# A change to a kernel

A Trainium2 kernel in Tile for eight cores. Each change is traced through the code before it is run; then its result is given, and at the end why.

## The inputs

From the reference program:

~~~python
kernel_name = 'mk_perceiver_d1_seqx_r8_e53472'
~~~

The reference program's inputs, by name, type and shape, before any split over the cores:

~~~text
x: bfloat16 [32, 64, 128]
ctx_1024: bfloat16 [32, 1601, 128]
L0_xattn_Wq: bfloat16 [128, 128]
L0_xattn_bq: bfloat16 [128]
L0_xattn_Wk: bfloat16 [128, 128]
L0_xattn_bk: bfloat16 [128]
L0_xattn_Wv: bfloat16 [128, 128]
L0_xattn_bv: bfloat16 [128]
L0_xattn_Wo: bfloat16 [128, 128]
L0_attn_w_qkv: bfloat16 [128, 384]
L0_attn_b_qkv: bfloat16 [384]
L0_attn_a_q: bfloat16 [8, 16]
L0_attn_b_q: bfloat16 [16, 8]
L0_attn_a_v: bfloat16 [8, 16]
L0_attn_b_v: bfloat16 [16, 8]
L0_attn_w_proj: bfloat16 [128, 128]
L0_attn_b_proj: bfloat16 [128]
L0_ffn_gate_w: bfloat16 [8, 128]
L0_ffn_w1: bfloat16 [8, 512, 128]
L0_ffn_w2: bfloat16 [8, 128, 512]
L0_ffn_w3: bfloat16 [8, 512, 128]
~~~

## The kernel

This version passes the check below.

~~~python
import concourse.bass as bass
from concourse import mybir
from concourse.kernels.custom_comms.mesh import tile_mesh_allgather_device
F32 = mybir.dt.float32
BF = mybir.dt.bfloat16
AF = mybir.ActivationFunctionType
ALU = mybir.AluOpType
AX = mybir.AxisListType
B, N, E, H, M = 4, 64, 128, 16, 1601
SCALE = 8 ** -0.5
SHIFT = -60.0
KAPQ, KAPK = 6.5, 8.0
SHARD = ("core_a", "core_b", "hbm")
def input_shard_spec():
    return {"x": (SHARD, None, None), "ctx_1024": (SHARD, None, None)}
def bc(ap, axis, n):
    return ap.unsqueeze(axis).broadcast_to([*ap.shape[:axis], n, *ap.shape[axis:]])
class K:
    def __init__(self, tc, ins, outs):
        self.tc, self.nc, self.ins, self.outs = tc, tc.nc, ins, outs
        self.uid = 0
    def sb(self, shape, dt, name, tag=None, bufs=None):
        kw = {}
        if bufs:
            kw["bufs"] = bufs
        return self.pool.tile(shape, dt, name=name, tag=tag or name, **kw)
    def pkv(self, shape, dt=F32):
        return self.psk.tile(shape, dt, name="pk", tag="pk")
    def pm(self, shape, dt=F32, g=0):
        if g:
            return self.pss.tile(shape, dt, name="s", tag="s")
        return self.psm.tile(shape, dt, name="pm", tag="pm")
    def load(self):
        nc, ins = self.nc, self.ins
        nc.scalar.preload_act_table_set("exp_and_others")
        self.ctxT = [self.sb([128, M], BF, f"ctxT{b}") for b in range(B)]
        self.xin = self.sb([128, 2, E], BF, "xin")
        self.wnat = self.sb([128, 4, E], BF, "wnat")
        self.rows = self.sb([16, E], BF, "rows")
        self.wqkv = self.sb([128, 384], BF, "wqkv")
        self.wproj = self.sb([128, E], BF, "wproj")
        self.bproj = self.sb([1, E], BF, "bproj")
        self.w1T = self.sb([128, 4096], BF, "w1T")
        self.w3T = self.sb([128, 4096], BF, "w3T")
        self.w2T = self.sb([128, 4, 1024], BF, "w2T")
        def ctx(b, lo, hi):
            nc.sync.dma_start_transpose(out=self.ctxT[b][:, lo:hi], in_=ins["ctx_1024"][b][lo:hi, :])
        def wl(q, i, k):
            q.dma_start(out=self.wnat[:, i, :], in_=ins["L0_xattn_" + k][:, :])
        nc.scalar.dma_start(out=self.xin[:], in_=ins["x"].rearrange("(g b) n d -> (b n) g d", b=2))
        ctx(0, 0, 512)
        wl(nc.scalar, 0, "Wk")
        wl(nc.scalar, 1, "Wq")
        wl(nc.scalar, 2, "Wv")
        ctx(0, 512, 1600)
        g = nc.gpsimd
        self.consts0()
        g.dma_start(out=self.rows[0:4, :], in_=ins["ctx_1024"][:, 1600, :])
        row = lambda n, lo, hi, at: g.dma_start(out=self.rows[at : at + (hi - lo) // 128, :], in_=ins[n][lo:hi].rearrange("(o d) -> o d", d=128))
        row("L0_xattn_bq", 0, 128, 4)
        self.consts1()
        row("L0_xattn_bv", 0, 128, 5)
        row("L0_attn_b_qkv", 0, 128, 6)
        row("L0_attn_b_qkv", 256, 384, 7)
        g.dma_start(out=self.rows[8:16, :], in_=ins["L0_ffn_gate_w"][:, :])
        wl(g, 3, "Wo")
        g.dma_start(out=self.wqkv[:], in_=ins["L0_attn_w_qkv"][:, :])
        g.dma_start(out=self.wproj[:], in_=ins["L0_attn_w_proj"][:, :])
        g.dma_start(out=self.bproj[:], in_=ins["L0_attn_b_proj"].rearrange("(o d) -> o d", o=1))
        self.lora = {}
        for k in ("q", "v"):
            a = self.sb([8, 16], BF, "la" + k)
            b_ = self.sb([16, 8], BF, "lb" + k)
            g.dma_start(out=a[:], in_=ins["L0_attn_a_" + k][:, :])
            g.dma_start(out=b_[:], in_=ins["L0_attn_b_" + k][:, :])
            self.lora[k] = (a, b_)
        for b in range(1, B):
            ctx(b, 0, 1600)
        nc.sync.dma_start_transpose(out=self.w1T[:], in_=ins["L0_ffn_w1"].rearrange("e h d -> (e h) d"))
        nc.sync.dma_start_transpose(out=self.w3T[:], in_=ins["L0_ffn_w3"].rearrange("e h d -> (e h) d"))
        nc.sync.dma_start_transpose(out=self.w2T[:], in_=ins["L0_ffn_w2"].rearrange("e d h -> (e d) h"))
    def consts0(self):
        g = self.nc.gpsimd
        self.half = self.sb([128, 1], F32, "half")
        g.memset(self.half[:], -0.5)
        self.ident = self.sb([128, 128], BF, "ident")
        g.memset(self.ident[:], 0.0)
        g.affine_select(out=self.ident[:], in_=self.ident[:], pattern=[[-1, 128]], base=0, channel_multiplier=1, compare_op=ALU.not_equal, fill=1.0)
        m16 = self.sb([128, 16], BF, "m16")
        g.memset(m16[:], 1.0)
        g.affine_select(out=m16[:], in_=m16[:], pattern=[[-8, 16]], base=0, channel_multiplier=1, compare_op=ALU.is_ge, fill=0.0)
        g.affine_select(out=m16[:], in_=m16[:], pattern=[[8, 16]], base=7, channel_multiplier=-1, compare_op=ALU.is_ge, fill=0.0)
        self.m16 = m16
    def consts1(self):
        g = self.nc.gpsimd
        self.ones = self.sb([1, 128], BF, "ones")
        g.memset(self.ones[:], 1.0)
        self.vaug = [self.sb([128, 13, 8, 17], BF, f"vaug{b}") for b in range(B)]
        for b in range(B):
            g.memset(self.vaug[b][:, :, :, 16:17], 1.0)
        self.v2aug = [self.sb([128, 8, 17], BF, f"v2aug{b}") for b in range(2)]
        for b in range(2):
            g.memset(self.v2aug[b][:, :, 16:17], 1.0)
    def masks(self):
        nc = self.nc
        m16 = self.m16
        self.par = self.sb([128, 2], F32, "par")
        nc.vector.tensor_reduce(out=self.par[:], in_=m16[:].rearrange("p (a b) -> p b a", b=2), axis=AX.X, op=ALU.add)
    def prep_w(self, i):
        nc = self.nc
        ps = self.pm([128, E], BF)
        nc.tensor.transpose(ps[:], self.wnat[:, i, :], self.ident[:])
        nc.vector.tensor_copy(self.wT[:, i, :], ps[:])
    def prep_rows(self):
        nc = self.nc
        ps = self.pm([128, 16], BF)
        nc.tensor.transpose(ps[:], self.rows[:], self.ident[0:16, 0:16])
        self.cols = self.sb([128, 16], BF, "cols")
        nc.vector.tensor_copy(self.cols[:], ps[:])
        self.gateT = self.cols[:, 8:16]
        self.biasf = self.sb([128, 4], F32, "biasf")
        nc.vector.tensor_copy(self.biasf[:], self.cols[:, 4:8])
        for b in range(B):
            nc.vector.tensor_copy(self.ctxT[b][:, 1600:1601], self.cols[:, b : b + 1])
    def prep2(self):
        nc = self.nc
        self.prep_w(3)
        yield
        self.wo2 = self.sb([128, 2, E], BF, "wo2")
        self.wp2 = self.sb([128, 2, E], BF, "wp2")
        for hh in range(2):
            nc.vector.tensor_scalar(out=self.wo2[:, hh, :], in0=self.wT[:, 3, :], scalar1=self.par[:, hh : hh + 1], scalar2=None, op0=ALU.mult)
            nc.vector.tensor_scalar(out=self.wp2[:, hh, :], in0=self.wproj[:], scalar1=self.par[:, hh : hh + 1], scalar2=None, op0=ALU.mult)
        yield
        i8 = self.ident[0:8, 0:8]
        r8 = self.sb([8, 16, 8], BF, "r8")
        nc.vector.tensor_copy(r8[:], bc(i8, 1, 16))
        self.wqv = self.sb([128, 2, E], BF, "wqv")
        self.bqv = self.sb([128, 2], BF, "bqv")
        self.bqf = self.sb([128, 2], F32, "bqf")
        for i, k in enumerate(("q", "v")):
            a, b_ = self.lora[k]
            bt = self.sb([16, 16, 8], BF, "bt" + k)
            nc.vector.tensor_copy(bt[:], bc(b_[:], 1, 16))
            yield
            ps = self.pm([16, 128])
            nc.tensor.matmul(ps[:], a[:], r8[:].rearrange("p a b -> p (a b)"), start=True, stop=True)
            aT = self.sb([16, 128], BF, "aT" + k)
            nc.vector.tensor_scalar(out=aT[:], in0=ps[:], scalar1=2.0, scalar2=None, op0=ALU.mult)
            yield
            ps2 = self.pm([128, 128])
            nc.tensor.matmul(ps2[:], aT[:], bt[:].rearrange("p a b -> p (a b)"), start=True, stop=True)
            m = self.sb([128, 16, 8], F32, "bdf" + k)
            nc.vector.tensor_tensor(out=m[:], in0=ps2[:].rearrange("p (a b) -> p a b", b=8), in1=bc(self.m16[:], 2, 8), op=ALU.mult)
            mb = self.sb([128, 128], BF, "bdm" + k)
            nc.vector.tensor_add(mb[:], m[:].rearrange("p a b -> p (a b)"), self.ident[:])
            wsl = self.wqkv[:, 0:128] if k == "q" else self.wqkv[:, 256:384]
            yield
            ps3 = self.pm([128, 128], BF)
            nc.tensor.transpose(ps3[:], wsl, self.ident[:])
            wt = self.sb([128, 128], BF, "wt" + k)
            nc.vector.tensor_copy(wt[:], ps3[:])
            yield
            ps4 = self.pm([128, 130])
            nc.tensor.matmul(ps4[:, 0:128], wt[:], mb[:], start=True, stop=True)
            nc.tensor.matmul(ps4[:, 128:129], mb[:], self.cols[:, 6 + i : 7 + i], start=True, stop=True)
            nc.vector.tensor_copy(self.wqv[:, i, :], ps4[:, 0:128])
            nc.vector.tensor_copy(self.bqv[:, i : i + 1], ps4[:, 128:129])
            nc.vector.tensor_copy(self.bqf[:, i : i + 1], ps4[:, 128:129])
            yield
        ps = self.pm([128, 2, E])
        nc.tensor.matmul(ps[:, 0, :], self.cols[:, 5:6].broadcast_to([128, 128]), self.wT[:, 3, :], start=True, stop=True)
        nc.tensor.matmul(ps[:, 1, :], self.bqv[:, 1:2].broadcast_to([128, 128]), self.wproj[:], start=True, stop=False)
        nc.tensor.matmul(ps[:, 1, :], self.ones[:], self.bproj[:], start=False, stop=True)
        self.crow = self.sb([128, 2, E], F32, "crow")
        nc.vector.tensor_copy(self.crow[:], ps[:])
        self.xc = self.sb([128, 2, E], F32, "xc")
        nc.gpsimd.tensor_tensor(self.xc[:], self.xin[:], bc(self.crow[:, 0, :], 1, 2), ALU.add)
        yield
    def layernorm(self, x, tag, g=0):
        nc = self.nc
        st = self.sb([128, 6], F32, "st" + tag, bufs=2)
        mv = self.sb([128, 2], F32, "mv" + tag, bufs=2)
        nc.vector.bn_stats(st[:], x)
        nc.vector.bn_aggr(mv[:], st[:])
        ve = self.sb([128, 1], F32, "ve" + tag, bufs=2)
        nc.vector.tensor_scalar(out=ve[:], in0=mv[:, 1:2], scalar1=1e-5, scalar2=None, op0=ALU.add)
        rs = self.sb([128, 1], F32, "rs" + tag, bufs=2)
        nc.gpsimd.tensor_tensor(rs[:], ve[:], self.half[:], ALU.pow)
        yield
        xn = self.sb([128, E], BF, "xn" + tag, bufs=2)
        nc.vector.tensor_scalar(out=xn[:], in0=x, scalar1=mv[:, 0:1], scalar2=rs[:, 0:1], op0=ALU.subtract, op1=ALU.mult)
        yield
        ps = self.pm([128, 128], BF, g)
        nc.tensor.transpose(ps[:], xn[:], self.ident[:])
        t = self.sb([128, 128], BF, "tp" + tag, bufs=2)
        nc.vector.tensor_copy(t[:], ps[:])
        yield
        return t
    def make_bd(self, qps, bias, tag, engines):
        nc = self.nc
        qc = self.sb([128, 128], BF, "qc" + tag, bufs=2)
        nc.vector.tensor_scalar(out=qc[:], in0=qps, scalar1=bias, scalar2=KAPQ, op0=ALU.add, op1=ALU.min)
        nc.vector.tensor_scalar(out=qc[:], in0=qc[:], scalar1=-KAPQ, scalar2=None, op0=ALU.max)
        out = []
        for bp, eng in enumerate(engines):
            bd = self.sb([128, 16, 64], BF, f"bd{tag}{bp}", bufs=2)
            q = qc[:, bp * 64 : bp * 64 + 64]
            for h0 in (0, 8):
                self.last_pool = eng.tensor_tensor(out=bd[:, h0 : h0 + 8], in0=bc(q, 1, 8), in1=bc(self.m16[:, h0 : h0 + 8], 2, 64), op=ALU.mult)
            out.append(bd)
        yield
        return out
    def q_pair(self, g):
        nc = self.nc
        xnT = yield from self.layernorm(self.xin[:, g, :], "a")
        ps = self.pm([128, 128])
        nc.tensor.matmul(ps[:], self.wT[:, 1, :], xnT[:], start=True, stop=True)
        self.bds[g] = yield from self.make_bd(ps[:], self.biasf[:, 0:1], "a", (nc.gpsimd if g else nc.vector, nc.gpsimd))
    def kv(self, b):
        nc = self.nc
        kt = self.kt[b] = self.sb([128, M], BF, f"kt{b}")
        for c0 in range(0, 13, 4):
            lo, hi = c0 * 128, min(M, c0 * 128 + 512)
            ps = self.pkv([128, 512])
            nc.tensor.matmul(ps[:, : hi - lo], self.wT[:, 0, :], self.ctxT[b][:, lo:hi], start=True, stop=True)
            nc.vector.tensor_scalar(out=kt[:, lo:hi], in0=ps[:, : hi - lo], scalar1=KAPK, scalar2=-KAPK, op0=ALU.min, op1=ALU.max)
            yield
            ps = self.pkv([128, 4, 8, 16])
            nch = min(4, 13 - c0)
            for j in range(nch):
                k0, k1 = (c0 + j) * 128, min(M, (c0 + j) * 128 + 128)
                nc.tensor.matmul(ps[: k1 - k0, j].rearrange("p a b -> p (a b)"), self.ctxT[b][:, k0:k1], self.wT[:, 2, :], start=True, stop=True)
            kp = 128 if nch == 4 else 65
            nc.vector.tensor_copy(self.vaug[b][:kp, c0 : c0 + nch, :, 0:16], ps[:kp, :nch])
            yield
    def scores(self, b, c):
        nc = self.nc
        k0, k1 = c * 128, min(M, c * 128 + 128)
        kp = k1 - k0
        bdf = self.bds[b // 2][b % 2][:].rearrange("p a n -> p (a n)")
        s = self.pss.tile([128, 1024], F32, name="s", tag="s")
        for i in range(2):
            nc.tensor.matmul(s[:kp, i * 512 : i * 512 + 512], self.kt[b][:, k0:k1], bdf[:, i * 512 : i * 512 + 512], start=True, stop=True)
        return s, kp
    def exp(self, s, kp):
        p = self.sb([128, 1024], BF, "p", bufs=6)
        self.nc.scalar.activation(p[:kp, :], s[:kp, :], AF.Exp, scale=SCALE, bias=SHIFT)
        return p
    def av(self, b, c, kp, p):
        if c == 0:
            self.po[b] = self.pso.tile([128, 8, 17], F32, name="po", tag="po")
        po = self.po[b]
        for hp in range(8):
            self.nc.tensor.matmul(po[:, hp, :], p[:kp, hp * 128 : hp * 128 + 128], self.vaug[b][:kp, c, hp, :], start=(c == 0 and hp == 0), stop=(c == 12 and hp == 7), skip_group_check=True)
    def normalise1(self, po, tag):
        nc = self.nc
        rd = self.sb([128, 8], F32, "rd" + tag, bufs=2)
        nc.vector.reciprocal(rd[:], po[:, :, 16])
        on = self.sb([128, 8, 16], BF, "on" + tag, bufs=2)
        nc.vector.tensor_tensor(out=on[:], in0=po[:, :, 0:16], in1=bc(rd[:], 2, 16), op=ALU.mult)
        return on
    def normalise2(self, on, tag, g=0):
        nc = self.nc
        ps = self.pkv([128, 128], BF) if tag == "x" else self.pm([128, 128], BF, g)
        nc.tensor.transpose(ps[:], on[:].rearrange("p a b -> p (a b)"), self.ident[:])
        t = self.sb([128, 128], BF, "ot" + tag, bufs=2)
        nc.vector.tensor_copy(t[:], ps[:])
        return t
    def project(self, ots, w2, g):
        nc = self.nc
        ps = self.pm([128, 128], F32, g)
        for bp in range(2):
            for hh in range(2):
                nc.tensor.matmul(ps[64 * bp : 64 * bp + 64, :], ots[bp][:, hh * 64 : hh * 64 + 64], w2[:, hh, :], start=(hh == 0), stop=(hh == 1))
        return ps
    def tail(self, g):
        nc = self.nc
        ps = self.project([self.ots[2 * g], self.ots[2 * g + 1]], self.wo2, g)
        x1 = self.sb([128, E], F32, "x1", bufs=2)
        nc.vector.tensor_add(x1[:], ps[:], self.xc[:, g, :])
        xnT = yield from self.layernorm(x1[:], "b", g)
        x1c = self.sb([128, E], F32, "x1c", bufs=2)
        nc.gpsimd.tensor_tensor(x1c[:], x1[:], self.crow[:, 1, :], ALU.add)
        ps = self.pm([128, 3, 128], F32, g)
        nc.tensor.matmul(ps[:, 0, :], self.wqv[:, 0, :], xnT[:], start=True, stop=True)
        nc.tensor.matmul(ps[:, 1, :], self.wqkv[:, 128:256], xnT[:], start=True, stop=True)
        nc.tensor.matmul(ps[:, 2, :], xnT[:], self.wqv[:, 1, :], start=True, stop=True)
        kc = self.sb([128, 128], BF, "kc", bufs=2)
        nc.vector.tensor_scalar(out=kc[:], in0=ps[:, 1, :], scalar1=KAPK, scalar2=-KAPK, op0=ALU.min, op1=ALU.max)
        bd = yield from self.make_bd(ps[:, 0, :], self.bqf[:, 0:1], "b", (nc.gpsimd, nc.gpsimd) if g == 0 else (nc.vector, nc.vector))
        if g == 0:
            self.hold = self.last_pool.ins
        va = self.v2aug[g]
        nc.vector.tensor_copy(va[:, :, 0:16], ps[:, 2, :].rearrange("p (a b) -> p a b", b=16))
        yield
        p = self.sb([128, 1024], BF, "p2", bufs=2)
        s = [self.pm([128, 512], F32, g) for i in range(2)]
        for i in range(2):
            for bp in range(2):
                nc.tensor.matmul(s[i][64 * bp : 64 * bp + 64, :], kc[:, bp * 64 : bp * 64 + 64], bd[bp][:, 8 * i : 8 * i + 8].rearrange("p a n -> p (a n)"), start=True, stop=True)
        for i in range(2):
            nc.scalar.activation(p[:, i * 512 : i * 512 + 512], s[i][:], AF.Exp, scale=SCALE, bias=SHIFT)
        if g:
            nc.scalar.preload_act_table_set("silu_and_others")
        yield
        ons = []
        for bp in range(2):
            po = self.pm([128, 8, 17], F32, g)
            for hp in range(8):
                nc.tensor.matmul(po[:, hp, :], p[64 * bp : 64 * bp + 64, hp * 128 : hp * 128 + 128], va[64 * bp : 64 * bp + 64, hp, :], start=(hp == 0), stop=(hp == 7), skip_group_check=True)
            ons.append(self.normalise1(po, "b"))
            yield
        ots = []
        for bp in range(2):
            ots.append(self.normalise2(ons[bp], "b", g))
        yield
        ps = self.project(ots, self.wp2, g)
        x2 = self.sb([128, E], F32, "x2", bufs=2)
        nc.vector.tensor_add(x2[:], ps[:], x1c[:])
        xT = yield from self.layernorm(x2[:], "c", g)
        ps = self.pm([128, 8], F32, g)
        nc.tensor.matmul(ps[:], xT[:], self.gateT, start=True, stop=True)
        sc = self.sb([128, 8], F32, "sc", bufs=2)
        nc.vector.tensor_copy(sc[:], ps[:])
        top = self.sb([128, 8], F32, "top", bufs=2)
        nc.vector.max(top[:], sc[:])
        mid = self.sb([128, 1], F32, "mid", bufs=2)
        nc.vector.tensor_scalar(out=mid[:], in0=top[:, 0:1], scalar1=top[:, 1:2], scalar2=-0.5, op0=ALU.add, op1=ALU.mult)
        yield
        ex = self.sb([128, 8], F32, "ex", bufs=2)
        nc.scalar.activation(ex[:], sc[:], AF.Tanh, bias=mid[:, 0:1])
        em = self.sb([128, 8], F32, "em", bufs=2)
        nc.vector.tensor_scalar(out=em[:], in0=sc[:], scalar1=top[:, 1:2], scalar2=(0.25 if g == 0 else 0.5), op0=ALU.is_ge, op1=ALU.mult)
        yield
        cw = self.sb([128, 8], F32, "cw", bufs=2)
        nc.vector.scalar_tensor_tensor(out=cw[:], in0=ex[:], scalar=1.0, in1=em[:], op0=ALU.add, op1=ALU.mult)
        self.moe_in[g] = (x2, xT, cw)
        yield
    def moe_down(self, g, e, hs):
        nc = self.nc
        py = self.pkv([128, 128])
        for c in range(4):
            nc.tensor.matmul(py[:], hs[c], self.w2T[:, c, e * 128 : e * 128 + 128], start=(c == 0), stop=(c == 3))
        x2, _, cw = self.moe_in[g]
        src = x2 if e == 0 else self.acc[g]
        dst = self.sb([128, E], F32, "acc", bufs=4) if e < 7 else None
        nc.vector.scalar_tensor_tensor(out=(dst[:] if dst else self.res[:, g, :]), in0=py[:], scalar=cw[:, e : e + 1], in1=src[:], op0=ALU.mult, op1=ALU.add)
        self.acc[g] = dst
    def up(self, g, e, cs, dst):
        for w, t in zip((self.w1T, self.w3T), dst):
            for i, c in enumerate(cs):
                self.nc.tensor.matmul(t[:, i * 128 : i * 128 + 128], w[:, e * 512 + c * 128 : e * 512 + c * 128 + 128], self.moe_in[g][1][:], start=True, stop=True)
    def moe_slow(self, g):
        nc = self.nc
        halves = [(e, k) for e in range(8) for k in range(2)]
        def up(e, k):
            t = self.pm([128, 2, 256])
            self.up(g, e, (2 * k, 2 * k + 1), (t[:, 0], t[:, 1]))
            return t
        cur = up(*halves[0])
        hs = []
        yield
        for i, (e, k) in enumerate(halves):
            th = self.sb([128, 256], BF, "th", bufs=2)
            nc.scalar.activation(th[:], cur[:, 0], AF.Tanh, scale=0.5)
            nxt = up(*halves[i + 1]) if i < 15 else None
            if k == 0 and e > 0:
                self.moe_down(g, e - 1, hs)
                hs = []
            yield
            u = self.sb([128, 256], BF, "u", bufs=2)
            nc.vector.scalar_tensor_tensor(out=u[:], in0=th[:], scalar=1.0, in1=cur[:, 0], op0=ALU.add, op1=ALU.mult)
            h = self.sb([128, 256], BF, "h", bufs=4)
            nc.vector.tensor_tensor(out=h[:], in0=u[:], in1=cur[:, 1], op=ALU.mult)
            hs += [h[:, 0:128], h[:, 128:256]]
            cur = nxt
        yield
        self.moe_down(g, 7, hs)
        yield
    def moe_fast(self, g):
        nc = self.nc
        def up(e):
            t = self.pss.tile([128, 1024], F32, name="s", tag="s")
            self.up(g, e, range(4), (t[:, 0:512], t[:, 512:1024]))
            return t
        cur = up(0)
        prev = None
        for e in range(8):
            nxt = up(e + 1) if e < 7 else None
            if prev:
                self.moe_down(g, e - 1, prev)
            u = self.sb([128, 512], BF, "uf", bufs=2)
            nc.scalar.activation(u[:], cur[:, 0:512], AF.Silu)
            h = self.sb([128, 512], BF, "hf", bufs=2)
            nc.vector.tensor_tensor(out=h[:], in0=u[:], in1=cur[:, 512:1024], op=ALU.mult)
            prev = [h[:, c * 128 : c * 128 + 128] for c in range(4)]
            cur = nxt
        self.moe_down(g, 7, prev)
    def finish_batch(self, b):
        on = self.normalise1(self.po[b], "x")
        yield
        self.ots[b] = self.normalise2(on, "x")
        yield
    def run(self):
        tc, nc = self.tc, self.nc
        with tc.sbuf_pool(name="sb", bufs=1) as self.pool, tc.psum_pool(name="pss", bufs=2) as self.pss, tc.psum_pool(name="pso", bufs=1) as self.pso, tc.psum_pool(name="psk", bufs=1) as self.psk, tc.psum_pool(name="psm", bufs=2) as self.psm:
            self.res = self.sb([128, 2, E], BF, "res")
            self.every = [self.sb([128, 8, E], BF, f"every{g}") for g in range(2)]
            self.wT = self.sb([128, 4, E], BF, "wT")
            self.kt, self.po, self.ots, self.bds, self.moe_in, self.acc = {}, {}, {}, {}, {}, {}
            with tc.manual_schedule():
                self.body()
            tc.hold_ready_signals([list(range(8))], self.hold)
            for g in range(2):
                tile_mesh_allgather_device(tc, self.every[g][:], self.res[:, g, :], "R p f -> S p R f", replica_groups=[list(range(8))])
                nc.sync.dma_start(out=self.outs[0].rearrange("(r g b) n d -> (b n) g r d", g=2, b=2)[:, g], in_=self.every[g][:])
    def body(self):
        self.load()
        self.masks()
        q0 = self.q_pair(0)
        next(q0)
        self.prep_w(0)
        next(q0)
        self.prep_w(1)
        next(q0)
        self.prep_rows()
        for _ in q0:
            pass
        kvg = (x for b in range(B) for x in self.kv(b))
        next(kvg)
        self.prep_w(2)
        next(kvg)
        self.done = set()
        def fillers():
            yield from self.prep2()
            yield from self.q_pair(1)
            while 1 not in self.done:
                yield
            yield from self.tail(0)
            self.fast_fill = False
            yield from self.moe_slow(0)
        self.fast_fill = True
        fg = fillers()
        chunks = [(b, c) for b in range(B) for c in range(13)]
        s = self.scores(*chunks[0])
        prev = None
        urgent = None
        for t, (b, c) in enumerate(chunks):
            p = self.exp(*s)
            cur = (b, c, s[1], p)
            if t + 1 < len(chunks):
                s = self.scores(*chunks[t + 1])
            if prev:
                self.av(*prev)
                if prev[1] == 12:
                    urgent = self.finish_batch(prev[0])
            prev = cur
            next(kvg, None)
            if urgent:
                try:
                    next(urgent)
                except StopIteration:
                    urgent = None
                    self.done.add(b - 1)
            for _ in range(2 if self.fast_fill else 1):
                next(fg, None)
        self.av(*prev)
        for _ in self.finish_batch(3):
            pass
        t1 = self.tail(1)
        while next(t1, 1) is None:
            next(fg, None)
        for _ in fg:
            pass
        self.moe_fast(1)
def kernel(tc, ins, outs):
    K(tc, ins, outs).run()
~~~

## The check

Each version is built for the chip and then run in the instruction-level simulator with its race detector on. The run must end, and the outputs must be finite and agree with the reference within bounds. A version can fail by a data race, a semaphore race, a deadlock, NaN or inf, wrong values, a read of memory that it has not written, or a refusal by the build. The simulator fills memory that was never written with NaN and refuses most reads of bytes that still belong to an earlier tile. Tile gives a tile its slot at its first write; tiles of one tag take their slots in the order in which the code first writes them, while other ready work may be reordered; a deadlock over slots is found when the kernel is built.

## Change 1, to the kernel above

~~~diff
--- before.py
+++ after.py
@@ -36,7 +36,8 @@
         self.ctxT = [self.sb([128, M], BF, f"ctxT{b}") for b in range(B)]
         self.xin = self.sb([128, 2, E], BF, "xin")
         self.wnat = self.sb([128, 4, E], BF, "wnat")
-        self.rows = self.sb([16, E], BF, "rows")
+        self.rowsA = self.sb([5, E], BF, "rowsA")
+        self.rowsB = self.sb([12, E], BF, "rowsB")
         self.wqkv = self.sb([128, 384], BF, "wqkv")
         self.wproj = self.sb([128, E], BF, "wproj")
         self.bproj = self.sb([1, E], BF, "bproj")
@@ -53,17 +54,21 @@
         wl(nc.scalar, 1, "Wq")
         wl(nc.scalar, 2, "Wv")
         ctx(0, 512, 1600)
+        nc.sync.dma_start(out=self.rowsA[0:4, :], in_=ins["ctx_1024"][:, 1600, :])
+        for b in range(1, B):
+            ctx(b, 0, 1600)
+        nc.sync.dma_start_transpose(out=self.w1T[:], in_=ins["L0_ffn_w1"].rearrange("e h d -> (e h) d"))
+        nc.sync.dma_start_transpose(out=self.w3T[:], in_=ins["L0_ffn_w3"].rearrange("e h d -> (e h) d"))
+        nc.sync.dma_start_transpose(out=self.w2T[:], in_=ins["L0_ffn_w2"].rearrange("e d h -> (e d) h"))
+        self.consts0()
+    def load2(self):
+        nc, ins = self.nc, self.ins
         g = nc.gpsimd
-        self.consts0()
-        g.dma_start(out=self.rows[0:4, :], in_=ins["ctx_1024"][:, 1600, :])
-        row = lambda n, lo, hi, at: g.dma_start(out=self.rows[at : at + (hi - lo) // 128, :], in_=ins[n][lo:hi].rearrange("(o d) -> o d", d=128))
-        row("L0_xattn_bq", 0, 128, 4)
-        self.consts1()
-        row("L0_xattn_bv", 0, 128, 5)
-        row("L0_attn_b_qkv", 0, 128, 6)
-        row("L0_attn_b_qkv", 256, 384, 7)
-        g.dma_start(out=self.rows[8:16, :], in_=ins["L0_ffn_gate_w"][:, :])
-        wl(g, 3, "Wo")
+        row = lambda n, lo, hi, at: g.dma_start(out=self.rowsB[at : at + (hi - lo) // 128, :], in_=ins[n][lo:hi].rearrange("(o d) -> o d", d=128))
+        g.dma_start(out=self.wnat[:, 3, :], in_=ins["L0_xattn_Wo"][:, :])
+        row("L0_xattn_bv", 0, 128, 0)
+        row("L0_attn_b_qkv", 0, 384, 1)
+        g.dma_start(out=self.rowsB[4:12, :], in_=ins["L0_ffn_gate_w"][:, :])
         g.dma_start(out=self.wqkv[:], in_=ins["L0_attn_w_qkv"][:, :])
         g.dma_start(out=self.wproj[:], in_=ins["L0_attn_w_proj"][:, :])
         g.dma_start(out=self.bproj[:], in_=ins["L0_attn_b_proj"].rearrange("(o d) -> o d", o=1))
@@ -74,13 +79,9 @@
             g.dma_start(out=a[:], in_=ins["L0_attn_a_" + k][:, :])
             g.dma_start(out=b_[:], in_=ins["L0_attn_b_" + k][:, :])
             self.lora[k] = (a, b_)
-        for b in range(1, B):
-            ctx(b, 0, 1600)
-        nc.sync.dma_start_transpose(out=self.w1T[:], in_=ins["L0_ffn_w1"].rearrange("e h d -> (e h) d"))
-        nc.sync.dma_start_transpose(out=self.w3T[:], in_=ins["L0_ffn_w3"].rearrange("e h d -> (e h) d"))
-        nc.sync.dma_start_transpose(out=self.w2T[:], in_=ins["L0_ffn_w2"].rearrange("e d h -> (e d) h"))
     def consts0(self):
         g = self.nc.gpsimd
+        g.dma_start(out=self.rowsA[4:5, :], in_=self.ins["L0_xattn_bq"].rearrange("(o d) -> o d", o=1))
         self.half = self.sb([128, 1], F32, "half")
         g.memset(self.half[:], -0.5)
         self.ident = self.sb([128, 128], BF, "ident")
@@ -92,18 +93,20 @@
         g.affine_select(out=m16[:], in_=m16[:], pattern=[[8, 16]], base=7, channel_multiplier=-1, compare_op=ALU.is_ge, fill=0.0)
         self.m16 = m16
     def consts1(self):
-        g = self.nc.gpsimd
+        v = self.nc.vector
+        self.vaug = [self.sb([128, 13, 8, 17], BF, f"vaug{b}") for b in range(B)]
+        self.v2aug = [self.sb([128, 8, 17], BF, f"v2aug{b}") for b in range(2)]
+        for t in self.vaug:
+            v.memset(t[:, :, :, 16:17], 1.0)
+        for t in self.v2aug:
+            v.memset(t[:, :, 16:17], 1.0)
         self.ones = self.sb([1, 128], BF, "ones")
-        g.memset(self.ones[:], 1.0)
-        self.vaug = [self.sb([128, 13, 8, 17], BF, f"vaug{b}") for b in range(B)]
-        for b in range(B):
-            g.memset(self.vaug[b][:, :, :, 16:17], 1.0)
-        self.v2aug = [self.sb([128, 8, 17], BF, f"v2aug{b}") for b in range(2)]
-        for b in range(2):
-            g.memset(self.v2aug[b][:, :, 16:17], 1.0)
+        v.memset(self.ones[:], 1.0)
     def masks(self):
         nc = self.nc
         m16 = self.m16
+        self.mask8 = self.sb([128, 8], BF, "mask8")
+        nc.vector.tensor_add(self.mask8[:], m16[:, 0:8], m16[:, 8:16])
         self.par = self.sb([128, 2], F32, "par")
         nc.vector.tensor_reduce(out=self.par[:], in_=m16[:].rearrange("p (a b) -> p b a", b=2), axis=AX.X, op=ALU.add)
     def prep_w(self, i):
@@ -113,19 +116,21 @@
         nc.vector.tensor_copy(self.wT[:, i, :], ps[:])
     def prep_rows(self):
         nc = self.nc
-        ps = self.pm([128, 16], BF)
-        nc.tensor.transpose(ps[:], self.rows[:], self.ident[0:16, 0:16])
-        self.cols = self.sb([128, 16], BF, "cols")
+        ps = self.pm([128, 5], BF)
+        nc.tensor.transpose(ps[:], self.rowsA[:], self.ident[0:5, 0:5])
+        self.colsA = self.sb([128, 5], BF, "colsA")
+        nc.vector.tensor_copy(self.colsA[:], ps[:])
+        self.bqf0 = self.sb([128, 1], F32, "bqf0")
+        nc.vector.tensor_copy(self.bqf0[:], self.colsA[:, 4:5])
+    def prep2(self):
+        nc = self.nc
+        self.prep_w(3)
+        yield
+        ps = self.pm([128, 12], BF)
+        nc.tensor.transpose(ps[:], self.rowsB[:], self.ident[0:12, 0:12])
+        self.cols = self.sb([128, 12], BF, "cols")
         nc.vector.tensor_copy(self.cols[:], ps[:])
-        self.gateT = self.cols[:, 8:16]
-        self.biasf = self.sb([128, 4], F32, "biasf")
-        nc.vector.tensor_copy(self.biasf[:], self.cols[:, 4:8])
-        for b in range(B):
-            nc.vector.tensor_copy(self.ctxT[b][:, 1600:1601], self.cols[:, b : b + 1])
-    def prep2(self):
-        nc = self.nc
-        self.prep_w(3)
-        yield
+        self.gateT = self.cols[:, 4:12]
         self.wo2 = self.sb([128, 2, E], BF, "wo2")
         self.wp2 = self.sb([128, 2, E], BF, "wp2")
         for hh in range(2):
@@ -163,13 +168,13 @@
             yield
             ps4 = self.pm([128, 130])
             nc.tensor.matmul(ps4[:, 0:128], wt[:], mb[:], start=True, stop=True)
-            nc.tensor.matmul(ps4[:, 128:129], mb[:], self.cols[:, 6 + i : 7 + i], start=True, stop=True)
+            nc.tensor.matmul(ps4[:, 128:129], mb[:], self.cols[:, 1 + 2 * i : 2 + 2 * i], start=True, stop=True)
             nc.vector.tensor_copy(self.wqv[:, i, :], ps4[:, 0:128])
             nc.vector.tensor_copy(self.bqv[:, i : i + 1], ps4[:, 128:129])
             nc.vector.tensor_copy(self.bqf[:, i : i + 1], ps4[:, 128:129])
             yield
         ps = self.pm([128, 2, E])
-        nc.tensor.matmul(ps[:, 0, :], self.cols[:, 5:6].broadcast_to([128, 128]), self.wT[:, 3, :], start=True, stop=True)
+        nc.tensor.matmul(ps[:, 0, :], self.cols[:, 0:1].broadcast_to([128, 128]), self.wT[:, 3, :], start=True, stop=True)
         nc.tensor.matmul(ps[:, 1, :], self.bqv[:, 1:2].broadcast_to([128, 128]), self.wproj[:], start=True, stop=False)
         nc.tensor.matmul(ps[:, 1, :], self.ones[:], self.bproj[:], start=False, stop=True)
         self.crow = self.sb([128, 2, E], F32, "crow")
@@ -197,31 +202,39 @@
         nc.vector.tensor_copy(t[:], ps[:])
         yield
         return t
-    def make_bd(self, qps, bias, tag, engines):
+    def clampq(self, qps, bias, tag):
         nc = self.nc
         qc = self.sb([128, 128], BF, "qc" + tag, bufs=2)
         nc.vector.tensor_scalar(out=qc[:], in0=qps, scalar1=bias, scalar2=KAPQ, op0=ALU.add, op1=ALU.min)
         nc.vector.tensor_scalar(out=qc[:], in0=qc[:], scalar1=-KAPQ, scalar2=None, op0=ALU.max)
-        out = []
-        for bp, eng in enumerate(engines):
-            bd = self.sb([128, 16, 64], BF, f"bd{tag}{bp}", bufs=2)
-            q = qc[:, bp * 64 : bp * 64 + 64]
-            for h0 in (0, 8):
-                self.last_pool = eng.tensor_tensor(out=bd[:, h0 : h0 + 8], in0=bc(q, 1, 8), in1=bc(self.m16[:, h0 : h0 + 8], 2, 64), op=ALU.mult)
-            out.append(bd)
-        yield
-        return out
+        return qc
+    def blockdiag(self, qc, bp, eng, tag, mask):
+        nh = mask.shape[1]
+        bd = self.sb([128, nh, 64], BF, f"bd{tag}{bp}", bufs=2)
+        q = qc[:, bp * 64 : bp * 64 + 64]
+        for h0 in range(0, nh, 8):
+            self.last_pool = eng.tensor_tensor(out=bd[:, h0 : h0 + 8], in0=bc(q, 1, 8), in1=bc(mask[:, h0 : h0 + 8], 2, 64), op=ALU.mult)
+        return bd
     def q_pair(self, g):
         nc = self.nc
         xnT = yield from self.layernorm(self.xin[:, g, :], "a")
         ps = self.pm([128, 128])
         nc.tensor.matmul(ps[:], self.wT[:, 1, :], xnT[:], start=True, stop=True)
-        self.bds[g] = yield from self.make_bd(ps[:], self.biasf[:, 0:1], "a", (nc.gpsimd if g else nc.vector, nc.gpsimd))
+        qc = self.clampq(ps[:], self.bqf0[:], "a")
+        yield
+        if g == 0:
+            self.bds[0] = self.blockdiag(qc, 0, nc.vector, "a", self.m16)
+            yield
+        else:
+            self.bds[2] = self.blockdiag(qc, 0, nc.gpsimd, "a", self.m16)
+        self.bds[2 * g + 1] = self.blockdiag(qc, 1, nc.gpsimd, "a", self.m16)
     def kv(self, b):
         nc = self.nc
         kt = self.kt[b] = self.sb([128, M], BF, f"kt{b}")
         for c0 in range(0, 13, 4):
             lo, hi = c0 * 128, min(M, c0 * 128 + 512)
+            if c0 == 8:
+                nc.vector.tensor_copy(self.ctxT[b][:, 1600:1601], self.colsA[:, b : b + 1])
             ps = self.pkv([128, 512])
             nc.tensor.matmul(ps[:, : hi - lo], self.wT[:, 0, :], self.ctxT[b][:, lo:hi], start=True, stop=True)
             nc.vector.tensor_scalar(out=kt[:, lo:hi], in0=ps[:, : hi - lo], scalar1=KAPK, scalar2=-KAPK, op0=ALU.min, op1=ALU.max)
@@ -238,7 +251,7 @@
         nc = self.nc
         k0, k1 = c * 128, min(M, c * 128 + 128)
         kp = k1 - k0
-        bdf = self.bds[b // 2][b % 2][:].rearrange("p a n -> p (a n)")
+        bdf = self.bds[b][:].rearrange("p a n -> p (a n)")
         s = self.pss.tile([128, 1024], F32, name="s", tag="s")
         for i in range(2):
             nc.tensor.matmul(s[:kp, i * 512 : i * 512 + 512], self.kt[b][:, k0:k1], bdf[:, i * 512 : i * 512 + 512], start=True, stop=True)
@@ -288,9 +301,10 @@
         nc.tensor.matmul(ps[:, 2, :], xnT[:], self.wqv[:, 1, :], start=True, stop=True)
         kc = self.sb([128, 128], BF, "kc", bufs=2)
         nc.vector.tensor_scalar(out=kc[:], in0=ps[:, 1, :], scalar1=KAPK, scalar2=-KAPK, op0=ALU.min, op1=ALU.max)
-        bd = yield from self.make_bd(ps[:, 0, :], self.bqf[:, 0:1], "b", (nc.gpsimd, nc.gpsimd) if g == 0 else (nc.vector, nc.vector))
-        if g == 0:
-            self.hold = self.last_pool.ins
+        qc = self.clampq(ps[:, 0, :], self.bqf[:, 0:1], "b")
+        bd = [self.blockdiag(qc, 1, nc.gpsimd, "b", self.mask8)]
+        self.hold = self.hold or self.last_pool.ins
+        bd.insert(0, self.blockdiag(qc, 0, nc.vector, "b", self.mask8))
         va = self.v2aug[g]
         nc.vector.tensor_copy(va[:, :, 0:16], ps[:, 2, :].rearrange("p (a b) -> p a b", b=16))
         yield
@@ -298,7 +312,7 @@
         s = [self.pm([128, 512], F32, g) for i in range(2)]
         for i in range(2):
             for bp in range(2):
-                nc.tensor.matmul(s[i][64 * bp : 64 * bp + 64, :], kc[:, bp * 64 : bp * 64 + 64], bd[bp][:, 8 * i : 8 * i + 8].rearrange("p a n -> p (a n)"), start=True, stop=True)
+                nc.tensor.matmul(s[i][64 * bp : 64 * bp + 64, :], kc[64 * i : 64 * i + 64, bp * 64 : bp * 64 + 64], bd[bp][64 * i : 64 * i + 64].rearrange("p a n -> p (a n)"), start=True, stop=True)
         for i in range(2):
             nc.scalar.activation(p[:, i * 512 : i * 512 + 512], s[i][:], AF.Exp, scale=SCALE, bias=SHIFT)
         if g:
@@ -401,6 +415,7 @@
         on = self.normalise1(self.po[b], "x")
         yield
         self.ots[b] = self.normalise2(on, "x")
+        self.done.add(b)
         yield
     def run(self):
         tc, nc = self.tc, self.nc
@@ -408,6 +423,7 @@
             self.res = self.sb([128, 2, E], BF, "res")
             self.every = [self.sb([128, 8, E], BF, f"every{g}") for g in range(2)]
             self.wT = self.sb([128, 4, E], BF, "wT")
+            self.hold = None
             self.kt, self.po, self.ots, self.bds, self.moe_in, self.acc = {}, {}, {}, {}, {}, {}
             with tc.manual_schedule():
                 self.body()
@@ -417,55 +433,63 @@
                 nc.sync.dma_start(out=self.outs[0].rearrange("(r g b) n d -> (b n) g r d", g=2, b=2)[:, g], in_=self.every[g][:])
     def body(self):
         self.load()
+        self.consts1()
         self.masks()
         q0 = self.q_pair(0)
         next(q0)
+        self.load2()
         self.prep_w(0)
+        kvg = (x for b in range(B) for x in self.kv(b))
+        kvn = 1
         next(q0)
         self.prep_w(1)
         next(q0)
         self.prep_rows()
-        for _ in q0:
-            pass
-        kvg = (x for b in range(B) for x in self.kv(b))
+        next(q0)
         next(kvg)
+        next(q0)
         self.prep_w(2)
-        next(kvg)
         self.done = set()
         def fillers():
+            for _ in q0:
+                yield
+            yield
+            yield from self.q_pair(1)
             yield from self.prep2()
-            yield from self.q_pair(1)
             while 1 not in self.done:
                 yield
             yield from self.tail(0)
-            self.fast_fill = False
             yield from self.moe_slow(0)
-        self.fast_fill = True
         fg = fillers()
         chunks = [(b, c) for b in range(B) for c in range(13)]
         s = self.scores(*chunks[0])
-        prev = None
+        pend = []
         urgent = None
         for t, (b, c) in enumerate(chunks):
             p = self.exp(*s)
-            cur = (b, c, s[1], p)
             if t + 1 < len(chunks):
-                s = self.scores(*chunks[t + 1])
-            if prev:
-                self.av(*prev)
-                if prev[1] == 12:
-                    urgent = self.finish_batch(prev[0])
-            prev = cur
-            next(kvg, None)
-            if urgent:
-                try:
+                s2 = self.scores(*chunks[t + 1])
+            n = 0
+            while pend and n < 2 and not (urgent and pend[0][1] == 0):
+                a = pend.pop(0)
+                self.av(*a)
+                n += 1
+                if a[1] == 12:
+                    urgent = self.finish_batch(a[0])
                     next(urgent)
-                except StopIteration:
+                    break
+            else:
+                if urgent:
+                    next(urgent)
                     urgent = None
-                    self.done.add(b - 1)
-            for _ in range(2 if self.fast_fill else 1):
-                next(fg, None)
-        self.av(*prev)
+            pend.append((b, c, s[1], p))
+            s = s2
+            while kvn < min(32, (t + 5) * 8 / 13):
+                next(kvg)
+                kvn += 1
+            next(fg, None)
+        for a in pend:
+            self.av(*a)
         for _ in self.finish_batch(3):
             pass
         t1 = self.tail(1)
~~~

### Trace

1. The hunks in order.
   - `rows` [16,E] splits into `rowsA` [5,E] and `rowsB` [12,E].
   - `load` moves the last context row and all transposing DMAs onto sync and calls `consts0` last. `load2` holds the gpsimd loads.
   - `consts0` gains the `bq` load. The `consts1` memsets move to vector. `masks` adds `mask8` [128,8].
   - `prep_rows` makes `colsA` and `bqf0`. `prep2` makes `cols` [128,12] with new indices.
   - `make_bd` splits into `clampq` and `blockdiag`. `bds` is now keyed by batch, and `q_pair` yields differently.
   - `kv` writes column 1600 at `c0 == 8`.
   - `tail` contracts over 64 partitions per half, and `hold` is set through `or`.
   - `finish_batch` adds to `done`. `body` gets `pend`, `kvn` pacing and a new filler order.

2. Rows: who writes every byte? `rowsA[0:4]` is written on sync and `rowsA[4:5]` in `consts0`, so all 5 rows are filled. `rowsB` gets row 0 (bv), rows 1 to 3 (384/128 = 3 rows of b_qkv) and rows 4 to 11 (gate), so all 12 are filled. After the transpose, column 0 is bv, 1 is q, 3 is v and 4:12 is the gate. The readers use `cols[:, 0:1]`, `1 + 2 * i : 2 + 2 * i` (1:2 then 3:4) and `gateT = self.cols[:, 4:12]`. Each reader meets its own vector.

3. `ps = self.pm([128, 5], BF)` is an odd transpose. Does it damage anything? The Trainium skill's PSUM page says that 2-byte transposes write slots in pairs, and that a last slot without a partner is paired with zero. The sixth half-word is therefore zeroed. It lies in the same padded bank, which belongs to this tile alone, and only columns 0 to 4 are copied. The unit-step run starts on a word boundary, so the five values land at their own addresses. No line printed shows a refusal of this width.

4. Names and first writes before the loop. `load` ends with `consts0` (ident, half, m16), then `consts1`, then `masks`. q0 yields three times in `layernorm`, once after `clampq`, and once after `bds[0]`.
   - Nexts 1 to 3 finish the layernorm, with `prep_w(0)` and `prep_w(1)` between them.
   - `prep_rows` writes `bqf0` before next 4, which reads it and `wT[:,1]`.
   - `next(kvg)` needs `wT[:,0]`, already written. Next 5 makes `bds[0]`.
   - `prep_w(2)` precedes the first V step.
   - `bds[1]` is made at the first `next(fg)` (t=0), and `scores(1,0)` is issued at t=12. `bds[2]` and `bds[3]` come at t=5, with use from t=25.

   Tags `bda0` and `bda1` have two slots for two tiles each.

5. Column 1600: is it written before use? It is copied at `c0 == 8`, where K reads 1024:1536. Columns 1536:1601 are first read at `c0 == 12`. `colsA` exists from `prep_rows`, and the DMA fills 0:1600, which is disjoint.

6. Pacing: does K or V lag? Each batch yields 8 times, 32 in all. K group j of batch b is done at 8b+2j+1 and V at 8b+2j+2. Before `scores(t+1)` the count is ceil((t+4)·8/13), capped at 32.
   - t=3, chunk 4: needs 3, has 5.
   - t=11, c=12: needs 7, has 10.
   - t=12, (1,0): needs 9, has 10.
   - t=38, (3,0): needs 25, has 26.
   - t=50, (3,12): needs 31, has 32.

   V for av at t=1 needs 2 and has 4; at t=14 it needs 10 and has 12. `next(kvg)` runs exactly 32 times for 32 yields, so no StopIteration escapes.

7. `pend` and slots. At t=1 chunk 0 is popped, and one chunk stays pending after each trip. At t=13 (0,12) is popped, `normalise1` runs, and the loop breaks. At t=14 `pend[0][1] == 0` with urgent set stops the pops; the `else` runs `normalise2` and adds to `done`. Two chunks are now pending. At t=15 both are popped. At most three `p` tiles are live against 6 slots. `po` has one slot; `po[1]` is first written at t=15, after the t=13 reads. At t=51 chunk 50 is popped, chunk 51 runs after the loop, then `finish_batch(3)`. The stale `s2` there is never used.

8. Filler order. q0 ends at t=0, `q_pair(1)` takes t=1 to 4, and `prep2` takes t=5 to 17. (1,12) is popped at t=26 and `done` holds 1 at t=27, so `tail(0)` starts after `wo2`, `crow`, `xc` and `gateT` exist. Its first step reads `ots[0]` and `ots[1]`; `ots[2]`, which reuses an `otx` slot, comes at t=40. No slot wait points forward here.

9. Half contraction: are the values the same? Partition p belongs to head p//8. `mask8` adds the two halves of `m16`, so it is 1 where (p//8)%8 equals a. Restricted to partitions 64i to 64i+63, only heads 8i to 8i+7 appear, in the order of `p`'s columns. The partitions left out were zero in the old block diagonal, so the sums are equal. `bd` is built as bp=1, then `insert(0, ...)` for bp=0, so the list order is right.

10. Do the matmuls at rows 64 share a bank with those at rows 0? The PSUM page warns that two different row tiles must not write one bank together. `s[i]` takes row tile i only; bp picks the column half. `s[0]` and `s[1]` are separate tiles, hence separate banks. Both are allocated after the `ps` reads by `clampq`, `kc` and `va`, so two slots suffice in `psm` and in `pss`.

11. `self.hold` starts None. `tail(0)` runs first and stores the gpsimd `blockdiag`, before the vector one changes `last_pool`. `tail(1)` keeps it. Pool work after the hold existed before (`pow`, `x1c`), and the new `blockdiag` waits only on vector's `qc`.

12. Engines and DMA. The vector memsets write SBUF, gpsimd reads `qc` and masks in SBUF, and PSUM is read by vector only. All transposing DMAs stay on sync, so there is one stream; `rowsA` on that queue is a plain copy. `moe_down`, `kv` and `normalise2("x")` share the one `pk` slot, but each reads its tile within its own step. No name of `biasf`, `rows`, `make_bd` or `fast_fill` survives.

13. Weighing: no fault was followed to a failure. The riskiest new accesses are the 64-row score matmuls, closed by one row tile per `s[i]`, and the odd transpose, closed by its own bank and a five-column read. The forecast is a pass, with some doubt left over the builder's view of the odd width.

Verdict before the run: it passes the check (chance of passing: 82 in 100).

### Result

The version passed the check.

## Why change 1 passed

A near version read memory that it had not written, or went out of bounds:

~~~text
concourse.bass_interp.WorkerFailure: Worker process crashed during simulation: 1 (exit code 1), 2 (exit code 1), 3 (exit code 1), 4 (exit code 1), 5 (exit code 1), 6 (exit code 1), 7 (exit code 1), 8 (exit code 1)
Worker 1 raised RuntimeError: Attempt to read data for sbuf tensor ctxT0_116 (id: 10) accessed memory that's partially uninitialized
(The other workers' errors are in this exception's `raised`, and on stderr.)
~~~

From that version to this one:

~~~diff
--- before.py
+++ after.py
@@ -125,7 +125,4 @@
     def prep2(self):
         nc = self.nc
-        for b in range(B):
-            nc.vector.tensor_copy(self.ctxT[b][:, 1600:1601], self.colsA[:, b : b + 1])
-        yield
         self.prep_w(3)
         yield
@@ -237,4 +234,6 @@
         for c0 in range(0, 13, 4):
             lo, hi = c0 * 128, min(M, c0 * 128 + 512)
+            if c0 == 8:
+                nc.vector.tensor_copy(self.ctxT[b][:, 1600:1601], self.colsA[:, b : b + 1])
             ps = self.pkv([128, 512])
             nc.tensor.matmul(ps[:, : hi - lo], self.wT[:, 0, :], self.ctxT[b][:, lo:hi], start=True, stop=True)
~~~

The place most easily broken is the last context row. The `ctx` calls fill columns 0 to 1599 of `ctxT[b]`, so column 1600 exists only once a vector copy from `colsA` writes it. The dependency tracker orders a reader only behind writers already issued in the code, so the copy must stand before the first read of that column.

In `kv`, the reads at `c0 == 12` cover 1536:1601, in the K matmul and again in the V matmul of the last chunk. The line under `if c0 == 8:` stands one group earlier in the same generator, so each batch gets its column first whatever the pacing. `colsA` is written by `prep_rows`, before the first `next(kvg)`.

The near version had these copies at the head of `prep2`, which the filler generator reaches only after q0 and `q_pair(1)`, in the filler call of t=5. By the pacing, batch 0's K read at `c0 == 12` is the seventh `kv` step, made in trip t=5: before t=5's filler call the count is already 7 (9·8/13 is 5.5, so 6 at t=4; 10·8/13 is 6.2, so 7 at t=5, and the `kvn` loop precedes `next(fg, None)`). The message names `ctxT0` as partially uninitialized, which fits that read. The rule comes from the code's order and the message.

On a chip. No chip run of this version is shown, and a pass in the simulator leaves that open.

The trace in hindsight. The forecast was right. Step 5 decided it: it found the copy at `c0 == 8` ahead of the read at `c0 == 12`. Recounted: step 6's values at t=3, 11, 12, 38 and 50 (5, 10, 10, 26, 32) hold, as do the 32 yields. Step 7's pops at t=13, 14 and 15 hold. Steps 4 and 8 hold in their filler times: one call at t=0 finishes q0 and stops at the bare `yield`, `q_pair(1)` yields four times, t=1 to t=4, and the call at t=5 makes `bds[2]` and `bds[3]` and goes on to the first of the 13 yields of `prep2`, the last at t=17. Step 6's formula is false at t=0, where the count is 1 and not 3, still enough for chunk 1; and the first `av` of batch 1 is at t=15, as step 7 says, not t=14, with the count still 12. Step 1 is false in that the transposing DMAs move onto sync: they were on sync already and only move earlier. Step 12 is false in "PSUM is read by vector only": the `Exp` activations read `s` from PSUM on scalar; what matters there is that no gpsimd instruction reads PSUM. The doubt over the five-column transpose is settled for the build and the simulator only.

To carry over. When a copy that completes a tile is placed in a generator, check that it is issued before the first read of those columns under the loop's pacing; putting it in the reader's own generator makes that independent of pacing.
